# A change to a kernel

A Trainium2 kernel in raw Bass. Each change is traced through the code before it is run; then its result is given, and at the end why.

## The inputs

From the reference program:

~~~python
kernel_name = 'mk_perceiver_d4_seqx_r4_e7b688'
~~~

The reference program's inputs, by name, type and shape:

~~~text
x: float32 [32, 32, 256]
ctx_1024: float32 [32, 257, 256]
mask_BxS2_ff1: float32 [32, 257]
L0_xattn_wq: float32 [256, 256]
L0_xattn_wk: float32 [256, 256]
L0_xattn_wv: float32 [256, 256]
L0_xattn_ln_gamma: float32 [256]
L0_xattn_ln_beta: float32 [256]
L0_xattn_dense_w: float32 [256, 256]
L0_xattn_dense_b: float32 [256]
L0_attn_W_Q: float32 [256, 256]
L0_attn_W_K: float32 [256, 256]
L0_attn_W_V: float32 [256, 256]
L0_attn_W_O: float32 [256, 256]
L0_ffn_scale: float32 [256]
L0_ffn_centroids: float32 [8, 256]
L0_ffn_up_w: float32 [8, 256, 1024]
L0_ffn_down_w: float32 [8, 512, 256]
L1_xattn_ln_g: float32 [256]
L1_xattn_ln_b: float32 [256]
L1_xattn_cln_g: float32 [256]
L1_xattn_cln_b: float32 [256]
L1_xattn_Wq: float32 [256, 1024]
L1_xattn_Wkv: float32 [256, 128]
L1_xattn_Wo: float32 [1024, 256]
L1_xattn_Wff1: float32 [256, 2048]
L1_xattn_Wff2: float32 [1024, 256]
L1_attn_W_attn: float32 [1536, 256]
L1_attn_W_proj: float32 [256, 1024]
L1_ffn_gate_w: float32 [8, 256]
L1_ffn_gate_b: float32 [8]
L1_ffn_w1: float32 [8, 256, 1024]
L1_ffn_b1: float32 [8, 1024]
L1_ffn_w3: float32 [8, 256, 1024]
L1_ffn_b3: float32 [8, 1024]
L1_ffn_w2: float32 [8, 512, 256]
L1_ffn_b2: float32 [8, 256]
L1_ffn_sw1: float32 [256, 1024]
L1_ffn_sb1: float32 [1024]
L1_ffn_sw3: float32 [256, 1024]
L1_ffn_sb3: float32 [1024]
L1_ffn_sw2: float32 [512, 256]
L1_ffn_sb2: float32 [256]
L2_xattn_Wq: float32 [256, 256]
L2_xattn_bq: float32 [256]
L2_xattn_Wk: float32 [256, 256]
L2_xattn_bk: float32 [256]
L2_xattn_Wv: float32 [256, 256]
L2_xattn_bv: float32 [256]
L2_xattn_Wo: float32 [256, 256]
L2_xattn_bo: float32 [256]
L2_attn_w_q: float32 [256, 256]
L2_attn_w_k: float32 [256, 64]
L2_attn_w_v: float32 [256, 64]
L2_attn_w_o: float32 [256, 256]
L2_ffn_gate_w: float32 [8, 256]
L2_ffn_expert_w: float32 [8, 256, 256]
L3_xattn_Wq: float32 [256, 512]
L3_xattn_Wkv: float32 [256, 1024]
L3_xattn_Wout: float32 [512, 256]
L3_xattn_gm: float32 [256]
L3_xattn_bm: float32 [256]
L3_xattn_gl: float32 [256]
L3_xattn_bl: float32 [256]
L3_attn_Wq: float32 [256, 256]
L3_attn_Wk: float32 [256, 256]
L3_attn_Wv: float32 [256, 256]
L3_attn_gq: float32 [16]
L3_attn_gk: float32 [16]
L3_attn_Wo: float32 [256, 256]
L3_attn_bo: float32 [256]
L3_attn_ln_w: float32 [256]
L3_attn_ln_b: float32 [256]
L3_ffn_Wg: float32 [256, 6]
L3_ffn_bg: float32 [6]
L3_ffn_W1: float32 [6, 256, 512]
L3_ffn_b1: float32 [6, 512]
L3_ffn_W2: float32 [6, 512, 256]
L3_ffn_b2: float32 [6, 256]
~~~

## The kernel

This version passes the check below. Parts that the changes do not touch are left out, as marked.

~~~python
from contextlib import ExitStack
import concourse.bass as bass
import numpy as np
from concourse import mybir
F32 = mybir.dt.float32
ALU = mybir.AluOpType
ACT = mybir.ActivationFunctionType
AX = mybir.AxisListType
P = 128
B, S, D = 32, 32, 256
CTX = 257
NT = B * S // P
# ... lines 13 to 16 left out
HALF = NT // 2
# ... lines 18 to 22 left out
class Core:
# ... lines 24 to 33 left out
        self.before = self.consts[:, 2 * P:2 * P + NT * NT].rearrange("p (a b) -> p a b", b=NT)
# ... lines 35 to 38 left out
        self.dve_step = Steps(self, "dve_step")
# ... lines 40 to 47 left out
        self.PS = es.enter_context(nc.psum_tensor("PS", [P, 8, 512], F32))
# ... lines 49 to 59 left out
        self.flip = Flip(self)
# ... lines 61 to 69 left out
    def keep_busy(self, bank, matmuls):
        for _ in range(matmuls):
            self.nc.tensor.matmul(self.PS[:, bank, 0:2 * P], self.ident, self.consts[:, 0:2 * P], start=True, stop=True)
# ... lines 73 to 142 left out
class Norm:
    def __init__(self, core):
        self.core, self.use = core, -1
# ... lines 146 to 150 left out
    def take(self, dve, written, tiles):
# ... lines 152 to 159 left out
        if tiles[-1] % HALF == HALF - 1:
# ... lines 161 to 164 left out
    def roots(self, act, use, half):
        c = self.core
        eps, scale = c.norms[use]
        tiles = slice(HALF * half, HALF * half + HALF)
        act.wait_ge(self.moments_done, 2 * use + half + 1)
        c.nc.scalar.activation(c.std[:, tiles], c.moments[:, tiles, 1], ACT.Sqrt, bias=eps, scale=scale).then_inc(self.std_done, 1)
    def shifts(self, dve, use, half):
        c, nc = self.core, self.core.nc
        tiles = slice(HALF * half, HALF * half + HALF)
# ... lines 174 to 199 left out
            every = ROWS_BY_ACT[0] + ROWS_BY_ACT[1]
            eng.wait_ge(self.rows_act, len(every) * self.use + every.index(t) + 1)
    def wait_rows(self, eng, half=1):
        self.wait_row(eng, ROWS_BY_ACT[half][-1])
        if half:
            self.wait_row(eng, ROWS_BY_DVE[-1])
class Flip:
    def __init__(self, core):
        self.core, self.use = core, 0
# ... lines 209 to 217 stand in the diff
            for t in range(HALF * half, HALF * half + HALF):
                if ch == 0:
                    wait_row(pe, t)
                last = nc.tensor.transpose(c.PS[:, 2 * half + ch, (t % HALF) * P:(t % HALF + 1) * P], src[:, t, ch * P:(ch + 1) * P], c.ident[:])
# ... lines 222 to 227 stand in the diff
        bank, to = c.PS[:, 2 * half, :], dst[:, 0, half * 512:(half + 1) * 512]
        if scale is None:
            last = nc.scalar.copy(to, bank)
        elif bias is None:
            last = nc.scalar.activation(to, bank, ACT.Copy, scale=scale[:, 0:1])
        else:
            last = nc.scalar.activation(to, bank, ACT.Identity, bias=bias[:, 0:1], scale=scale[:, 0:1])
        last.then_inc(self.copied_act, 1)
    def vector(self, dve, half, dst, scale=None, bias=None, nth=0):
        c, nc = self.core, self.core.nc
        dve.wait_ge(self.flipped, 4 * (self.use + nth) + 2 * half + 2)
        bank, to = c.PS[:, 2 * half + 1, :], dst[:, 1, half * 512:(half + 1) * 512]
        if scale is None:
            last = nc.vector.tensor_copy(to, bank)
        elif bias is None:
            last = nc.vector.tensor_scalar(to, bank, scale[:, 1:2], None, ALU.mult)
        else:
            last = nc.vector.tensor_scalar(to, bank, scale[:, 1:2], bias[:, 1:2], ALU.mult, ALU.add)
        last.then_inc(self.copied_dve, 1)
    def ready(self, eng, half=1, nth=0):
        eng.wait_ge(self.copied_act, 2 * (self.use + nth) + half + 1)
        eng.wait_ge(self.copied_dve, 2 * (self.use + nth) + half + 1)
def bcast(ap, axis, n):
# ... lines 251 to 260 stand in the diff
        self.QK, self.V = sb("QK", [P, NT, 2 * D]), sb("V", [P, NT, kv_heads * 16])
        self.raw = self.QK if kv_heads == 16 else sb("raw", [P, NT, self.width])
        self.Q, self.K = self.QK[:, :, 0:D], self.QK[:, :, D:2 * D]
        self.QT, self.K2 = sb("QT", [P, C, NT * P]), sb("K2", [P, C, B, 2, S])
        self.scores, self.probs, self.probsT = (two(n, [P, 16, S]) for n in ("scores", "probs", "probsT"))
        self.blocks = [sb(f"blocks{i}", [P, 16, TB, 17]) for i in range(3)]
        self.shared_blocks = kind != "softmax"
        self.top, self.inverse = two("top", [P, 16]), two("inverse", [P, 16])
        self.rows = two("rows", [P, 16, 16])
        self.qk_done, self.v_done = sem("qk_done"), sem("v_done")
        self.qk_copied, self.v_copied = sem("qk_copied"), sem("v_copied")
        self.summed, self.rooted, self.qk_rows = sem("summed"), sem("rooted"), sem("qk_rows")
# ... lines 273 to 279 left out
        nc, PS = self.core.nc, self.core.PS
# ... lines 281 to 286 left out
            if values:
                self.project_values(pe, xT_v, wv, (t,))
    def project_values(self, pe, xT, wv, tiles):
        nc, PS = self.core.nc, self.core.PS
        for t in tiles:
            if t >= 2:
                pe.wait_ge(self.v_copied, t - 1)
            for c in range(C):
                last = nc.tensor.matmul(PS[:, 6 + t % 2, 0:16 * self.kv_heads], xT[:, c, t * P:(t + 1) * P], wv[:, c, :], start=(c == 0), stop=(c == 1))
            last.then_inc(self.v_done, 1)
# ... lines 297 to 305 stand in the diff
                    last = nc.tensor.transpose(PS[:, 2 * n + c, (t % 4) * P:(t % 4 + 1) * P], rows[:, t, c * P:(c + 1) * P], self.core.ident[:])
                    if t % 4 == 3:
                        last.then_inc(self.turned, 1)
    def project_tensor(self, pe, xT, wqk, wv):
        flip = self.core.flip
        flip.ready(pe, 0)
        self.core.enter(pe)
        self.project(pe, xT, xT, wqk, wv, (0, 1))
        flip.tensor(pe, 1)
        self.project(pe, xT, xT, wqk, wv, (2, 3))
        flip.ready(pe, 1)
        self.project(pe, xT, xT, wqk, wv, range(HALF, NT))
# ... lines 318 to 322 left out
        nc, PS = self.core.nc, self.core.PS
# ... lines 324 to 331 left out
        nc, PS = self.core.nc, self.core.PS
# ... lines 333 to 336 left out
    def copy_values(self, act, t):
        act.wait_ge(self.v_done, t + 1)
        self.core.nc.scalar.copy(self.V[:, t, :], self.core.PS[:, 6 + t % 2, 0:16 * self.kv_heads]).then_inc(self.v_copied, 1)
    def copy_projections(self, act, side_of, squares=None, size=None, second_half=None, values_from=0, **root):
        nc, PS = self.core.nc, self.core.PS
        def roots(t):
            act.wait_ge(self.summed, t + 1)
            nc.scalar.activation(size[:, t, :], size[:, t, :], ACT.Sqrt, **root).then_inc(self.rooted, 1)
        for t in range(NT):
            act.wait_ge(self.qk_done, t + 1)
            bank = PS[:, 4 + t % 2, 0:self.width]
            done = nc.scalar.copy(self.raw[:, t, :], bank)
            if squares is not None:
                if t >= 2:
                    act.wait_ge(self.summed, t - 1)
                done = nc.scalar.activation(squares[t % 2][:], bank, ACT.Square)
# ... lines 353 to 374 left out
    def sum_squares(self, dve, t, squares, size):
        dve.wait_ge(self.qk_copied, t + 1)
        self.core.nc.vector.reduce_sum(size[:, t, :], squares[t % 2][:].rearrange("p (h d) -> p h d", d=16), AX.X).then_inc(self.summed, 1)
# ... lines 378 to 383 left out
    def attend_tensor(self, pe, wo):
        nc, PS, HT = self.core.nc, self.core.PS, self.core.HT
# ... lines 386 to 404 left out
                for g in range(4):
                    last = nc.tensor.matmul(out[32 * g:32 * (g + 1)], self.probsT[t % 2][:, 4 * n + g, :],
                                            self.blocks[t % 3][:, 4 * n + g].rearrange("p b d -> p (b d)"), start=True, stop=True)
            last.then_inc(self.out_done, 1)
        def proj(t):
            pe.wait_ge(self.out_copied, t + 1)
            if t % 2 == 0 and t >= 4:
                pe.wait_ge(self.added, t // 2 - 1)
            for c in range(C):
# ... lines 414 to 419 stand in the diff
        compare(0)
        for t in range(NT + 2):
            if t + 1 < NT:
                compare(t + 1)
            if 1 <= t <= NT:
                weigh(t - 1)
            if t >= 2:
                proj(t - 2)
    def attend_scalar(self, act, batch_of, gated=None):
        nc, PS = self.core.nc, self.core.PS
        def spread_values(t):
            if gated is not None:
                act.wait_ge(gated, t + 1)
            else:
                act.wait_ge(self.v_copied, t + 1)
# ... lines 435 to 476 left out
    def attend_gpsimd(self, pool, batch_of, factor=None, allowed=None, gated=None):
        nc = self.core.nc
        def last_block(t):
            pool.wait_ge(self.v_copied if gated is None else gated, t + 1)
# ... lines 481 to 498 left out
        nc, PS, X = self.core.nc, self.core.PS, self.core.X
# ... lines 500 to 551 left out
        self.core, self.at, self.pairs, self.rows_ready = core, at, pairs, rows_ready
# ... lines 553 to 586 left out
class Places:
    def __init__(self, core, es, name, experts, choices):
        self.core, self.E, self.K, self.T = core, experts, choices, choices * NT + experts - 1
        E, T = self.E, self.T
        sb = lambda x, shape, dt=F32: es.enter_context(core.nc.sbuf_tensor(f"{name}_{x}", shape, dt))
        self.ones = sb("ones", [P, P])
        self.tile_counts, self.before = sb("tile_counts", [P, NT, E]), sb("before", [P, NT, E])
# ... lines 594 to 610 left out
    def tensor(self, pe, chosen, chosen_done):
        nc, PS, n = self.core.nc, self.core.PS, NT * self.E
        pe.wait_ge(chosen_done, 1)
        rows = chosen[:].rearrange("p t e -> p (t e)")
        nc.tensor.matmul(PS[:, 4, 0:n], self.core.lower, rows, start=True, stop=True)
        nc.tensor.matmul(PS[:, 4, n:2 * n], self.ones[:], rows, start=True, stop=True).then_inc(self.counted, 1)
    def place_rows(self, dve, choices):
        nc, PS, E = self.core.nc, self.core.PS, self.E
# ... lines 619 to 621 left out
        by_tile = lambda bank: bank.rearrange("p (t e) -> p t e", e=E)
# ... lines 623 to 631 left out
        earlier = self.pairs[:, 1, :, 0:E]
# ... lines 633 to 641 left out
        nc, E, T = self.core.nc, self.E, self.T
# ... lines 643 to 679 left out
        nc, PS, N = self.core.nc, self.core.PS, self.K * NT
# ... lines 681 to 685 left out
        nc, PS, T, K = self.core.nc, self.core.PS, self.T, self.K
# ... lines 687 to 702 left out
class SortedExperts:
    def __init__(self, core, es, name, layer, kind, choices, shared=False):
        self.core, self.name, self.kind, self.layer = core, name, kind, layer
        self.E, self.K, self.S = EXPERTS[layer][0] - shared, choices, NT * shared
# ... lines 707 to 728 left out
        self.summed = sem("summed")
# ... lines 730 to 773 left out
    def nth(self, q, j):
# ... lines 775 to 778 left out
        S, T, places, dram = self.S, self.T, self.places, self.core.dram
        up_dram, down_dram = (dram[f"experts{self.layer}_{x}"].rearrange("e p n -> (e p) n") for x in ("up", "down"))
        for half in range(2):
# ... lines 782 to 797 left out
    def gather_rows(self, eng, parts):
        by_token = self.out_dram[0:self.K * NT * P, :].rearrange("(n p) d -> p n d", p=P)
        for n in range(self.N - RING, self.N):
            eng.wait_ge(self.stored[n % RING], 16 * self.nth(*divmod(n, RING)))
# ... lines 802 to 804 left out
        nc, S, T, places = self.core.nc, self.S, self.T, self.places
# ... lines 806 to 826 left out
    def tensor(self, pe, xT, between=lambda n: None):
        nc, PS, S, U = self.core.nc, self.core.PS, self.S, self.units
        def flip_rows(q, j):
            n = RING * q + j
            at_least(pe, self.copied, n - S)
            pe.wait_ge(self.rows_loaded[j], 16 * self.nth(q, j))
# ... lines 833 to 835 left out
        def up(q, j, shared):
            n = RING * q + j
            w = self.shared if shared else self.weights[j]
            if not shared:
                pe.wait_ge(self.up_in[j], 16 * self.nth(q, j))
                pe.wait_ge(self.copied, n + (1 - S))
            for u in range(U):
                if U == 2:
                    at_least(pe, (self.gate_done, self.hidden_done)[u], n)
                    bank, mats = 2 * u, [w[key][:, :, 512 * u:512 * (u + 1)] for key in ("up1", "up3")]
                else:
                    at_least(pe, self.hidden_done, n - (RING - 1))
                    bank, mats = 2 * j, [w["up"][:, :, a:a + 512] for a in range(0, w["up"].shape[2], 512)]
                for a, mat in enumerate(mats):
                    for m in range(4):
                        for c in range(C):
                            x = xT[:, c, bass.ds(n * P, P)] if shared else self.xT[j][:, c, :]
                            done = nc.tensor.matmul(PS[:, bank + a, m * P:(m + 1) * P], mat[:, c, m * P:(m + 1) * P], x, start=(c == 0), stop=(c == 1))
                done.then_inc(self.up_done, 1)
        def down(q, j, shared):
# ... lines 856 to 859 left out
            if not shared:
                pe.wait_ge(self.down_in[j], 16 * self.nth(q, j))
# ... lines 862 to 873 left out
        def finish():
            if self.kind == "swiglu":
                self.core.keep_busy(5, 5)
            down(*divmod(self.N - 1, RING), False)
        self.over(pe, lambda: S or flip_rows(0, 0), turn, finish)
        if self.K == 2:
            self.core.keep_busy(5, 12)
            self.sum_pairs(pe)
    def sum_pairs(self, pe):
        nc, PS = self.core.nc, self.core.PS
# ... lines 884 to 895 left out
        nc, PS, S = self.core.nc, self.core.PS, self.S
# ... lines 897 to 931 left out
    def vector(self, dve, between=lambda n: None, final=False):
        nc, PS, X, S, step = self.core.nc, self.core.PS, self.core.X, self.S, self.core.dve_step
        def copy_out(q, j, shared):
# ... lines 935 to 940 left out
            if not isinstance(n, int) or n >= S + RING:
                dve.wait_ge(self.stored[j], 16 * (self.nth(q, j) - 1))
# ... lines 943 to 979 left out
        for g in range(NT // 2):
# ... lines 981 to 988 left out
            if final:
                done.then_inc(self.summed, 1)
# ... lines 991 to 1003 left out
    nc, PS, n = core.nc, core.PS, wg.shape[2]
# ... lines 1005 to 1008 left out
    for half in range(2):
# ... lines 1010 to 1031 left out
        self.core = core
# ... lines 1033 to 1112 left out
    def tensor(self, pe):
        nc = self.core.nc
        pe.wait_ge(self.ready, 1)
        for k, of in enumerate((self.rstd, self.shift)):
            for h in range(2):
                done = nc.tensor.transpose(self.core.PS[0:B, 6, (2 * k + h) * P:(2 * k + h + 1) * P], of[:, :, h], self.core.ident[:])
        done.then_inc(self.rows_flipped, 1)
        for c in range(C):
            done = nc.tensor.transpose(self.core.PS[:, 7, c * B:(c + 1) * B], self.last[:, c * P:(c + 1) * P], self.core.ident[0:B, 0:B])
        done.then_inc(self.flipped, 1)
def l0_cross(core, load_next):
    nc, PS, norm, dve_step, act_step = core.nc, core.PS, core.norm, core.dve_step, core.act_step
# ... lines 1125 to 1128 left out
    HALF = NT // 2
# ... lines 1130 to 1139 left out
    with ExitStack() as es:
# ... lines 1141 to 1191 left out
        def _(pool):
# ... lines 1193 to 1200 left out
            def normalise_x(half):
                for t in range(HALF * half, HALF * half + HALF):
# ... lines 1203 to 1224 left out
        def _(pe):
# ... lines 1226 to 1260 left out
            def flip(half, done):
                for c in range(C):
                    for t in range(HALF):
                        last = nc.tensor.transpose(PS[:, 6 + c, t * P:(t + 1) * P], core.H[:, HALF * half + t, c * P:(c + 1) * P], core.ident[:])
                    last.then_inc(done, 1)
            def flip_x(half):
                pe.wait_ge(x_rows, HALF * half + HALF)
# ... lines 1268 to 1270 left out
            def queries(half):
# ... lines 1272 to 1275 left out
                for n in range(HALF):
                    t = HALF * half + n
# ... lines 1278 to 1282 left out
            def flip_queries(half):
                pe.wait_ge(q_rows, HALF * half + HALF)
# ... lines 1285 to 1289 left out
            def attend(t):
                pe.wait_ge(q_copied, 2 * (t // HALF) + 2)
# ... lines 1292 to 1300 left out
            def flip_attention(half, tiles):
                pe.wait_ge(att_rows, tiles[-1] + 1)
                for c in range(C):
                    for t in tiles:
                        last = nc.tensor.transpose(PS[:, 6 + c, (t % HALF) * P:(t % HALF + 1) * P], core.H[:, t, c * P:(c + 1) * P], core.ident[:])
                    if tiles[-1] == HALF * half + HALF - 1:
                        last.then_inc(att_flipped, 1)
            def flip_rows(half):
                bank = 4 * half
                for c in range(C):
                    pe.wait_ge(turned, 2 * half + c + 1)
                    for n in range(2):
                        for h in range(2):
                            to = PS[:, bank + n, :].rearrange("p (b c g h s) -> p c h g b s", c=C, g=PAIRS, h=2, s=2)
# ... lines 1315 to 1318 left out
            def bias(bank):
                nc.tensor.matmul(PS[:, bank, :].rearrange("p (t d) -> p t d", d=D), core.ident, bcast(dense_b, 1, 2), start=True, stop=False)
            def project(pair, bank):
                for n in range(2):
                    t = 2 * pair + n
                    for c in range(C):
                        last = nc.tensor.matmul(PS[:, bank, n * D:(n + 1) * D], core.HT[:, c, t * P:(t + 1) * P], dense[:, c, :],
# ... lines 1326 to 1382 left out
            core.keep_busy(0, 4)
        @block.scalar
        def _(act):
# ... lines 1386 to 1420 left out
            def query_roots(half):
                h = slice(HALF * half, HALF * half + HALF)
                nc.scalar.activation(qstd[:, h], qss[:, h], ACT.Sqrt, bias=core.eps6, scale=1.0 / D).then_inc(q_std, 1)
            def out_squares(pair, bank):
                act.wait_ge(out_done, pair + 1)
                for n in range(2):
                    t = 2 * pair + n
                    last = nc.scalar.activation(wide_sq[:, t, :], PS[:, bank, n * D:(n + 1) * D], ACT.Square, accum_out=oss[:, t:t + 1])
# ... lines 1429 to 1494 left out
        def _(dve):
# ... lines 1496 to 1537 left out
            def scale_query(t):
                if t % HALF == 0:
                    half = t // HALF
                    h = slice(HALF * half, HALF * half + HALF)
                    dve.wait_ge(q_std, half + 1)
                    dve_step(dve, nc.vector.reciprocal(qrstd[:, h], qstd[:, h]))
                nc.vector.scalar_tensor_tensor(core.H[:, t, :], PS[:, 6 + t % HALF // 2, (t % 2) * D:(t % 2 + 1) * D],
# ... lines 1545 to 1563 left out
            def add_out(pair, bank):
# ... lines 1565 to 1567 left out
                for n in range(2):
                    t = 2 * pair + n
                    last = nc.vector.scalar_tensor_tensor(core.H[:, t, :], PS[:, bank, n * D:(n + 1) * D], orstd[:, t:t + 1], gamma, ALU.mult, ALU.mult)
# ... lines 1571 to 1629 left out
            for pair, bank in enumerate((2, 3, 6, 7)):
                norm.take(dve, add_out(pair, bank), (2 * pair, 2 * pair + 1))
                if pair == 2:
                    norm.early_vector(dve)
def l0_self(core, load_next):
    nc, norm, flip, dve_step = core.nc, core.norm, core.flip, core.dve_step
# ... lines 1636 to 1638 left out
    with ExitStack() as es:
        at = SelfAttention(core, es, "l0a", "softmax", 16.0 ** -0.5)
        def pairs(rows):
            return rows.rearrange("p (h d two) -> p two h d", d=8, two=2)
        rotation = Rotation(core, es, at, pairs, cos, sin, at.qk_copied)
        block = core.block
        @block.sync
        def _(sp):
            core.enter(sp)
# ... lines 1648 to 1654 stand in the diff
        @block.gpsimd
        def _(pool):
            pool.wait_ge(core.weights_in[1], 16)
            at.set_ones(pool, batch_of)
            at.attend_gpsimd(pool, batch_of)
        @block.scalar
        def _(act):
            flip.scalar(act, 0, core.HT)
            norm.scalar(act)
# ... lines 1664 to 1685 left out
def l0_feed_forward(core, load_next):
    nc, PS, norm, flip, dve_step = core.nc, core.PS, core.norm, core.flip, core.dve_step
    E = EXPERTS[2][0]
    w = core.arena(2)
    cent, scale, number, scale_of = w.take(C, E), w.take(D), w.take(E), w.take(C)
    with ExitStack() as es:
# ... lines 1692 to 1709 left out
        def _(pool):
            pool.wait_ge(core.weights_in[2], 16)
            for half in range(2):
                tiles = slice(HALF * half, HALF * half + HALF)
                norm.wait_rows(pool, half)
                nc.gpsimd.tensor_tensor(R[:, tiles, :], core.H[:, tiles, :], bcast(scale, 1, HALF), ALU.mult).then_inc(scaled, 1)
            ex.places.name_rows(pool)
            pool.wait_ge(skips_done, 1)
            for t in range(NT):
                done = nc.gpsimd.tensor_scalar(core.X[:, t, :], core.X[:, t, :], more[:, t:t + 1], less[:, t:t + 1], ALU.mult, ALU.add)
            done.then_inc(skipped, 1)
# ... lines 1721 to 1728 stand in the diff
                nc.tensor.matmul(PS[:, 4, NT * E:NT * E + E], ones[:], cent2[:, c, :], start=(c == 0), stop=(c == 1))
            router_tensor(core, pe, XT, centm2, dist_done)
            ex.places.tensor(pe, gate, gate_done)
            core.keep_busy(7, 10)
            ex.places.find_tensor(pe, ex.gathered)
            core.keep_busy(7, 8)
            ex.tensor(pe, XT)
            core.keep_busy(0, 28)
        @block.scalar
        def _(act):
# ... lines 1739 to 1743 left out
            for t in range(NT):
                act.wait_ge(scaled, t // HALF + 1)
# ... lines 1746 to 1783 left out
def l1_cross(core, load_next):
    nc, PS, norm, flip, dve_step, cn = core.nc, core.PS, core.norm, core.flip, core.dve_step, core.ctx_norm
# ... lines 1786 to 1794 left out
    with ExitStack() as es:
# ... lines 1796 to 1816 left out
        kv_done, kv_scaled, odd_in, v_done, v_copied = sem("kv_done"), sem("kv_scaled"), [sem("odd_in0"), sem("odd_in1")], sem("v_done"), sem("v_copied")
# ... lines 1818 to 1848 left out
        def _(pool):
            nc.gpsimd.memset(mean_of[:], 1.0 / D)
            pool.wait_ge(core.weights_in[3], 16)
            for c in range(C):
                done = nc.gpsimd.tensor_scalar(scaled_kv[:, c, :], wkv[:, c, :], cln_g[:, c:c + 1], None, ALU.mult)
            done.then_inc(scaled_done, 1)
            for b in range(B):
                for n in range(2):
                    pool.wait_ge(total_done, 2 * b + n + 1)
                    p = probs[b % 2][:, 2 * n:2 * n + 2, 0:KEYS]
# ... lines 1859 to 1865 stand in the diff
            for c in range(C):
                done = nc.tensor.matmul(PS[:, 7, 0:2 * DH], mean_of[:], scaled_kv[:, c, :], start=(c == 0), stop=(c == 1))
            done.then_inc(mean_done, 1)
            flip.ready(pe, 0)
            for n in range(2 * HB):
                half, o = divmod(n, HB)
                if n == 2:
                    flip.tensor(pe, 1)
                if n == HB:
                    flip.ready(pe, 1)
# ... lines 1876 to 1903 left out
            def keys_values(b):
                pe.wait_ge(ctxT_in[b % 2], 16 * (b // 2 + 1))
                if b:
                    pe.wait_ge(v_copied, b)
# ... lines 1908 to 1936 left out
            def weigh(b):
                pe.wait_ge(v_copied, b + 1)
# ... lines 1939 to 1976 left out
            for b in range(B):
# ... lines 1978 to 1982 left out
                if b == B - 2:
                    pe.wait_ge(v_copied, B)
# ... lines 1985 to 2037 left out
        def _(dve):
# ... lines 2039 to 2064 left out
            def copy_values(b):
# ... lines 2066 to 2070 left out
                nc.vector.tensor_tensor(V[b % 3][:], PS[:, 6, 0:2 * P].rearrange("p (h e) -> p h e", h=2)[:, :, DH:P], bcast(less_V[:, b, :], 1, 2), ALU.add).then_inc(v_copied, 1)
# ... lines 2072 to 2129 left out
def l1_self(core, load_next):
    nc, PS, norm, flip = core.nc, core.PS, core.norm, core.flip
# ... lines 2132 to 2142 left out
    with ExitStack() as es:
# ... lines 2144 to 2167 left out
        @block.gpsimd
        def _(pool):
            pool.wait_ge(core.weights_in[4], 16)
            for i in range(2):
                last = nc.gpsimd.tensor_copy(blocks[i][:, :, :, 16], bcast(batch_of, 1, 16))
            last.then_inc(ones_set, 1)
            for n in range(PAIRS):
                pool.wait_ge(topped, n + 1)
                s = scores[n % 2][:].rearrange("p i h k -> p (i h) k")
# ... lines 2177 to 2183 stand in the diff
            def copied(m):
                pe.wait_ge(block_act, ACT_OF[m])
                if DVE_OF[m]:
                    pe.wait_ge(block_dve, DVE_OF[m])
            def project(m):
                half, (what, at) = kind_of(m)
                if m >= BLOCKS:
                    copied(m - 1)
                elif m >= 4:
                    copied(m - 4)
                bank = PS[:, bank_of(m), :]
                if what == "values":
                    for t in (at, at + 1):
                        for c in range(C):
                            done = nc.tensor.matmul(bank[:, (t % 2) * D:(t % 2 + 1) * D], core.HT[:, c, t * P:(t + 1) * P], wv[:, c, :],
                                                    start=(c == 0), stop=(c == 1))
                else:
                    weight = wk if what == "keys" else wq
                    for c in range(C):
                        done = nc.tensor.matmul(bank, weight[:, c, at * P:(at + 1) * P], core.HT[:, c, half * 512:(half + 1) * 512], start=(c == 0), stop=(c == 1))
# ... lines 2204 to 2269 left out
        def copy_block(eng, m, multiply, copy, copied):
            half, (what, at) = kind_of(m)
            eng.wait_ge(block_done, m + 1)
            bank = PS[:, bank_of(m), :]
            if what == "keys":
                for j in range(4):
                    done = multiply(K4[:, at, half * (B // 2):(half + 1) * (B // 2), j, :], bank.rearrange("p (b k) -> p b k", k=S), quarter_of[:, j:j + 1])
            elif what == "queries":
                done = copy(QT[:, at, half * 512:(half + 1) * 512], bank)
            else:
                done = copy(V[:, at:at + 2, :].rearrange("p t d -> p (t d)"), bank)
# ... lines 2281 to 2383 left out
def l1_feed_forward(core, load_next):
    nc, PS, norm, flip, dve_step = core.nc, core.PS, core.norm, core.flip, core.dve_step
    E = EXPERTS[5][0] - 1
    w = core.arena(5)
    wg, bg, number = w.take(C, E), w.take(E), w.take(E)
    with ExitStack() as es:
# ... lines 2390 to 2402 left out
            sp.dma_start(shared_b2[:], core.dram["experts5_down"][E, :, 4 * D:5 * D]).then_inc(shared_b2_in, 16)
            load_next(sp)
            ex.load(sp, core.H, norm.wait_rows)
        @block.gpsimd
        def _(pool):
            ex.places.name_rows(pool)
            pool.wait_ge(shared_b2_in, 16)
            norm.wait_rows(pool)
            nc.gpsimd.tensor_tensor(core.X[:], core.X[:], bcast(shared_b2[:], 1, NT), ALU.add).then_inc(shared_out, 1)
# ... lines 2412 to 2419 stand in the diff
            pe.wait_ge(core.shared_in, 32)
            def between(n):
                if n == 0:
                    ex.places.tensor(pe, chosen, chosen_done)
                elif n == 4:
                    ex.places.find_tensor(pe, ex.gathered)
            ex.tensor(pe, core.HT, between)
        @block.scalar
        def _(act):
# ... lines 2429 to 2482 left out
def l2_cross(core, load_next):
    nc, PS, norm, flip, dve_step = core.nc, core.PS, core.norm, core.flip, core.dve_step
# ... lines 2485 to 2492 left out
    with ExitStack() as es:
# ... lines 2494 to 2507 left out
        k_done, v_done, k_copied, v_copied = (sem(n) for n in ("k_done", "v_done", "k_copied", "v_copied"))
# ... lines 2509 to 2536 left out
        def _(pool):
            pool.wait_ge(core.weights_in[6], 16)
            nc.gpsimd.tensor_scalar(q_scale[:], half_of, -scale, None, ALU.mult).then_inc(q_scale_set, 1)
            pool.wait_ge(q_scale_set, 1)
            nc.gpsimd.tensor_tensor(q_bias[:], bcast(bq, 2, 2), bcast(q_scale[:], 1, C), ALU.mult).then_inc(q_bias_set, 1)
            pool.wait_ge(core.x_in, 16)
            norm.wait_rows(pool)
            nc.gpsimd.tensor_tensor(core.X[:], core.X[:], bcast(bo, 1, NT), ALU.add).then_inc(x_shifted, 1)
            for b in range(B):
                for n in range(2):
                    pool.wait_ge(total_done, 2 * b + n + 1)
                    p = probs[b % 2][:, 2 * n:2 * n + 2, 0:2 * P]
# ... lines 2549 to 2555 stand in the diff
                last = nc.tensor.matmul(PS[0:B, 7, 0:D], last_tokens[:, c, :], wv[:, c, :], start=(c == 0), stop=(c == 1))
            last.then_inc(last_v_done, 1)
            for n in range(4):
                half, o = divmod(n, 2)
                if n == 2:
                    flip.tensor(pe, 1)
                if o == 0:
                    flip.ready(pe, half)
                for c in range(C):
                    last = nc.tensor.matmul(PS[:, n, :], wq[:, c, o * P:(o + 1) * P], core.HT[:, c, half * 512:(half + 1) * 512],
                                            start=(c == 0), stop=(c == 1))
                last.then_inc(q_done, 1)
            def keys_values(b):
# ... lines 2569 to 2579 left out
                elif b:
                    pe.wait_ge(v_copied, b)
# ... lines 2582 to 2596 left out
            def flip_probs(b):
                pe.wait_ge(probs_done, 2 * b + 2)
                if b == 0:
                    pe.wait_ge(k_copied, 6)
                    pe.wait_ge(v_copied, 3)
                for half in range(2):
                    if half and b + 1 < B:
                        pe.wait_ge(v_copied, b + 2)
# ... lines 2605 to 2696 left out
        def _(dve):
# ... lines 2698 to 2711 left out
            def copy_values(b):
# ... lines 2713 to 2717 left out
                nc.vector.tensor_tensor(V[b % 3][:], PS[:, 5, :].rearrange("p (k d) -> p k d", k=2), bcast(V_last[:, b, :], 1, 2), ALU.subtract).then_inc(v_copied, 1)
# ... lines 2719 to 2768 left out
def l2_self(core, load_next):
    nc, norm, flip, dve_step = core.nc, core.norm, core.flip, core.dve_step
# ... lines 2771 to 2776 left out
    with ExitStack() as es:
        at = SelfAttention(core, es, "l2a", "capped", cap, KV_HEADS)
        at.tanh_scale = 16.0 ** -0.5 / cap
        squares = [core.sb(f"l2a_squares{i}", [P, HEADS * 16], es) for i in range(2)]
        size = core.sb("l2a_size", [P, NT, HEADS], es)
        normed = core.sem("l2a_normed")
        def pairs(rows):
            return rows.rearrange("p (h two d) -> p two h d", two=2, d=8)
        rotation = Rotation(core, es, at, pairs, cos, sin, normed)
        block = core.block
        @block.sync
        def _(sp):
            core.enter(sp)
# ... lines 2790 to 2796 stand in the diff
        @block.gpsimd
        def _(pool):
            pool.wait_ge(core.weights_in[7], 16)
            at.set_ones(pool, batch_of)
            at.attend_gpsimd(pool, batch_of, allowed=allowed)
        @block.scalar
        def _(act):
            flip.scalar(act, 0, core.HT)
            norm.scalar(act)
# ... lines 2806 to 2834 left out
def l2_feed_forward(core, load_next):
    nc, PS, norm, flip, dve_step = core.nc, core.PS, core.norm, core.flip, core.dve_step
    E = 8
    w = core.arena(8)
    experts, wg, number = w.take(C, E * D), w.take(C, E), w.take(E)
    with ExitStack() as es:
        sb = lambda n, shape: core.sb("l2f_" + n, shape, es)
        scores, gate = sb("scores", [P, NT, E]), sb("gate", [P, NT, E])
        best, place = sb("best", [P, NT]), sb("place", [P, NT])
        routed = core.sem("l2f_routed")
        expert_done, summed = core.sem("l2f_expert_done"), core.sem("l2f_summed")
        block = core.block
        @block.sync
        def _(sp):
            core.enter(sp)
# ... lines 2850 to 2856 stand in the diff
                for c in range(C):
                    last = nc.tensor.matmul(PS[:, t, :], core.HT[:, c, t * P:(t + 1) * P], experts[:, c, columns], start=(c == 0), stop=(c == 1))
                last.then_inc(expert_done, 1)
            for t in range(NT):
                if t == 0:
                    flip.ready(pe, 0)
                if t == 2:
                    flip.ready(pe, 1)
                pe.wait_ge(summed, t + 1)
                pair_of_experts(t, slice(0, 2 * D))
                if t == 0:
                    flip.tensor(pe, 1)
                if t < 4:
                    for u in ((0, 1), (2, 3), (4, 5), (6, 7))[t]:
                        last = route_tile(core, u, core.HT, wg)
                    if t == 3:
                        last.then_inc(routed, 1)
            with pe.Fori(0, E // 2 - 1) as i:
                for t in range(NT):
                    pe.wait_ge(summed, i * NT + (NT + t + 1))
                    pair_of_experts(t, bass.ds(i * (2 * D) + 2 * D, 2 * D))
        @block.scalar
        def _(act):
            flip.scalar(act, 0, core.HT)
            norm.scalar(act)
            flip.scalar(act, 1, core.HT)
            core.enter(act)
            norm.load_table(act)
            norm.early_scalar(act)
        @block.vector
        def _(dve):
            flip.vector(dve, 0, core.HT)
            dve.sem_inc(summed, 4)
            norm.vector(dve)
# ... lines 2891 to 2897 left out
            dve.sem_inc(summed, 4)
            first_best(core, dve, scores, number, best, place, gate)
            def add_pair(i, half):
                tiles = range(HALF * half, HALF * half + HALF)
                for t in tiles:
                    dve.wait_ge(expert_done, i * NT + (t + 1))
                    bank = PS[:, t, :].rearrange("p (e d) -> p e d", e=2)
                    step = nc.vector.scalar_tensor_tensor(core.X[:, t, :], bank[:, 0, :], gate[:, t, bass.ds(2 * i, 1)], core.X[:, t, :], ALU.mult, ALU.add)
                dve_step(dve, step)
                for t in tiles:
                    bank = PS[:, t, :].rearrange("p (e d) -> p e d", e=2)
                    step = nc.vector.scalar_tensor_tensor(core.X[:, t, :], bank[:, 1, :], gate[:, t, bass.ds(2 * i + 1, 1)], core.X[:, t, :],
                                                          ALU.mult, ALU.add)
                    step.then_inc(summed, 1)
            with dve.Fori(0, E // 2 - 1) as i:
# ... lines 2913 to 2915 left out
                dve.wait_ge(summed, i * NT + 2 * NT)
                dve_step.leave(E // 2 - 1)
            add_pair(E // 2 - 1, 0)
            dve.wait_ge(summed, (E // 2 + 1) * NT - HALF)
            norm.take(dve, None, range(HALF))
            add_pair(E // 2 - 1, 1)
            norm.early_vector(dve)
            dve.wait_ge(summed, (E // 2 + 1) * NT)
            norm.take(dve, None, range(HALF, NT))
def l3_cross(core, load_next):
    nc, PS, norm, flip, cn = core.nc, core.PS, core.norm, core.flip, core.ctx_norm
# ... lines 2927 to 2935 left out
    with ExitStack() as es:
# ... lines 2937 to 2963 left out
        def _(sp):
# ... lines 2965 to 2979 left out
                sp.dma_start(rest[DH * c:DH * c + 1, :, :], last_dram[:, c * P:(c + 1) * P].unsqueeze(0)).then_inc(rest_in, 16)
            sp.wait_ge(affine_done, 1)
            for f in range(TB):
                for c in range(C):
                    sp.dma_start(rest[DH * c + 1:DH * c + REST, :, :].rearrange("q (t f) d -> q f t d", f=TB)[:, f], core.H[f * S:(f + 1) * S, :, c * P:(c + 1) * P]).then_inc(rest_in, 16)
            for b in range(2, B):
                sp.wait_ge(keys_done, b - 1)
                load_transposed(b)
                sp.wait_ge(hat_done, b - 1)
# ... lines 2989 to 2995 stand in the diff
            for n in range(2 * M):
                half, m = divmod(n, M)
                if n == 2:
                    flip.tensor(pe, 1)
                if n == M:
                    flip.ready(pe, 1)
                if n >= 4:
                    pe.wait_ge(q_copied, n - 3)
                for c in range(C):
# ... lines 3005 to 3256 left out
def l3_self(core, load_next):
    nc, norm, flip, dve_step = core.nc, core.norm, core.flip, core.dve_step
# ... lines 3259 to 3263 left out
    with ExitStack() as es:
        at = SelfAttention(core, es, "l3a", "resonance", sharp)
# ... lines 3266 to 3271 left out
        normed_done, rooted_again = core.sem("l3a_normed_done"), core.sem("l3a_rooted_again")
        std_again = core.sb("l3a_std_again", [P, NT], es)
        shift_set = core.sem("l3a_shift_set")
        products_done, gates_done, gated = core.sem("l3a_products_done"), core.sem("l3a_gates_done"), core.sem("l3a_gated")
        biased = core.sem("l3a_biased")
        block = core.block
        @block.sync
        def _(sp):
            core.enter(sp)
# ... lines 3281 to 3287 stand in the diff
            at.project_values(pe, core.HT, wv, range(HALF))
            flip.tensor(pe, 1)
            for half in range(2):
                flip.tensor(pe, half, at.Q, lambda eng, t: eng.wait_ge(normed_done, t + 1), 1)
            flip.ready(pe, 1)
            flip.ready(pe, 0, 1)
            at.project(pe, at.QT, core.HT, wqk, wv, range(HALF), False)
            flip.ready(pe, 1, 1)
            at.project(pe, at.QT, core.HT, wqk, wv, range(HALF, NT))
# ... lines 3297 to 3314 left out
        def _(act):
# ... lines 3316 to 3319 left out
            for t in range(HALF):
# ... lines 3321 to 3325 left out
            at.copy_projections(act, side_of, squares, size, values_from=HALF)
# ... lines 3327 to 3331 left out
        def _(dve):
# ... lines 3333 to 3345 left out
            for t in range(NT + 2):
# ... lines 3347 to 3355 left out
                if t >= 2:
# ... lines 3357 to 3360 left out
                    dve.wait_ge(at.v_copied, u + 1)
# ... lines 3362 to 3368 left out
def l3_feed_forward(core, load_next):
    nc, PS, norm, flip, dve_step = core.nc, core.PS, core.norm, core.flip, core.dve_step
    E = EXPERTS[11][0]
    w = core.arena(11)
    wg, bg, number = w.take(C, E), w.take(E), w.take(E)
    with ExitStack() as es:
# ... lines 3375 to 3384 left out
        def _(sp):
            core.enter(sp)
            load_next(sp)
            ex.load(sp, core.H, norm.wait_rows)
            for g in range(NT // 2):
                rows = slice(2 * g * P, 2 * (g + 1) * P)
                sp.wait_ge(ex.summed, g + 1)
                sp.dma_start(core.dram["out"][rows, :].rearrange("(t p) d -> p t d", p=P), core.X[:, 2 * g:2 * g + 2, :]).then_inc(out_stored, 16)
            sp.wait_ge(out_stored, 16 * (NT // 2))
        @block.gpsimd
        def _(pool):
            ex.places.name_rows(pool)
# ... lines 3397 to 3404 stand in the diff
            core.keep_busy(5, 6)
            ex.places.tensor(pe, chosen, chosen_done)
            core.keep_busy(0, 18)
            ex.places.find_tensor(pe, ex.gathered)
            core.keep_busy(7, 8)
            ex.tensor(pe, core.HT)
        @block.scalar
        def _(act):
            norm.scalar(act)
            flip.scalar(act, 0, core.HT)
# ... lines 3415 to 3461 left out
        core = Core(nc, es, dram)
# ... lines 3463 to 3571 left out
~~~

## The check

Each version is built for the chip and then run in the instruction-level simulator with its race detector on. The run must end, and the outputs must be finite and agree with the reference within bounds. A version can fail by a data race, a semaphore race, a deadlock, NaN or inf, wrong values, a read of memory that it has not written, or a refusal by the build. The simulator fills memory that was never written with NaN and refuses most reads of bytes that still belong to an earlier tile. The race detector takes semaphore waits and drains, with what follows from them, as order. Queue order serves between TensorE's matmuls and transposes, except in the row-tile case below; on another engine it does not order a compute instruction's write after an earlier compute instruction's read, whatever the distance. It also counts as data races, when nothing orders them, two engines on one PSUM bank and 32-partition quadrant, reads included; two matmuls from different row tiles of one tiling mode into one bank and quadrant; and two Pool instructions in which different Q7 cores both read or both write the same 16 partitions, the cores being counted from each operand's start partition. A wait on an engine's compute instruction covers its earlier compute instructions. Most reads of SBUF or PSUM bytes last written under another tensor's name are refused, padding included.

## Change 1, to the kernel above

~~~diff
--- before.py
+++ after.py
@@ -209,9 +209,11 @@
         self.flipped = core.sem("flipped")
         self.copied_act = core.sem("flip_copied_act")
         self.copied_dve = core.sem("flip_copied_dve")
-    def tensor(self, pe, half, src=None, wait_row=None, nth=0):
+    def tensor(self, pe, half, src=None, wait_row=None, nth=0, idle=(4, 0, 0)):
         c, nc = self.core, self.core.nc
         src, wait_row = c.H if src is None else src, wait_row or c.norm.wait_row
+        bank, ahead, behind = idle
+        c.keep_busy(bank, ahead)
         if nth:
             self.ready(pe, half, nth - 1)
         for ch in range(C):
@@ -222,6 +224,7 @@
             last.then_inc(self.flipped, 1)
         if half == 0 and nth == 0:
             pe.drain().then_inc(c.left, 1)
+        c.keep_busy(bank, behind)
     def scalar(self, act, half, dst, scale=None, bias=None, nth=0):
         c, nc = self.core, self.core.nc
         act.wait_ge(self.flipped, 4 * (self.use + nth) + 2 * half + 1)
@@ -251,10 +254,12 @@
     shape = list(ap.shape)
     shape.insert(axis, n)
     return ap.unsqueeze(axis).to_broadcast(shape)
+IDLE = {"l0a": (0, 0, 0, 0, 3, 0, 2, 0, 3), "l2a": (0, 0, 1, 3, 4, 2, 2, 2, 3), "l3a": (0, 0, 0, 0, 12, 0, 0, 3, 5)}
 class SelfAttention:
     def __init__(self, core, es, name, kind, scale, kv_heads=16):
         self.core, self.name, self.kind, self.scale = core, name, kind, scale
         self.kv_heads, self.heads, self.width = kv_heads, 16 + kv_heads, (16 + kv_heads) * 16
+        self.idle = IDLE[name]
         sb = lambda n, shape: core.sb(f"{name}_{n}", shape, es)
         two = lambda n, shape: [sb(f"{n}{i}", shape) for i in range(2)]
         sem = lambda n: core.sem(f"{name}_{n}")
@@ -297,9 +302,14 @@
     def turn_tensor(self, pe, half):
         nc, PS = self.core.nc, self.core.PS
         if half:
+            pe.wait_ge(self.v_copied, NT - 1)
+            self.core.keep_busy(6, self.idle[4])
             pe.wait_ge(self.half_copied_act, 1)
             pe.wait_ge(self.half_copied_dve, 1)
         for t in range(4 * half, 4 * half + 4):
+            if t % 4 and self.idle[t]:
+                pe.wait_ge(self.v_copied, NT - 1)
+                self.core.keep_busy(6, self.idle[t])
             pe.wait_ge(self.qk_rows, t + 1)
             for n, rows in enumerate((self.Q, self.K)):
                 for c in range(C):
@@ -414,6 +424,7 @@
                 last = nc.tensor.matmul(PS[:, 6 + t // 2 % 2, (t % 2) * D:(t % 2 + 1) * D], HT[:, c, t * P:(t + 1) * P], wo[:, c, :],
                                         start=(c == 0), stop=(c == 1))
             last.then_inc(self.proj_done, 1)
+        self.core.keep_busy(6, self.idle[NT])
         pe.wait_ge(self.half_copied_act, 2)
         pe.wait_ge(self.half_copied_dve, 2)
         pe.wait_ge(self.v_copied, NT)
@@ -1648,7 +1659,7 @@
             load_next(sp)
         @block.tensor
         def _(pe):
-            flip.tensor(pe, 0)
+            flip.tensor(pe, 0, idle=(4, 2, 2))
             pe.wait_ge(core.weights_in[1], 16)
             at.project_tensor(pe, core.HT, wqk, wv)
             at.attend_tensor(pe, wo)
@@ -1721,8 +1732,8 @@
             ex.move_rows(pool)
         @block.tensor
         def _(pe):
-            flip.tensor(pe, 0)
-            flip.tensor(pe, 1)
+            flip.tensor(pe, 0, idle=(4, 1, 2))
+            flip.tensor(pe, 1, idle=(4, 0, 3))
             core.enter(pe)
             pe.wait_ge(dist_ready, 1)
             for c in range(C):
@@ -1859,7 +1870,7 @@
                     nc.gpsimd.tensor_tensor(p, p, bcast(total[b % 2][:, 2 * n:2 * n + 2], 2, KEYS), ALU.mult).then_inc(probs_done, 1)
         @block.tensor
         def _(pe):
-            flip.tensor(pe, 0)
+            flip.tensor(pe, 0, idle=(4, 0, 4))
             core.enter(pe)
             pe.wait_ge(core.weights_in[3], 16)
             pe.wait_ge(scaled_done, 1)
@@ -2177,7 +2188,7 @@
                 nc.gpsimd.tensor_tensor(s, s, bcast(top[n % 2][:].rearrange("p i h -> p (i h)"), 2, S), ALU.subtract).then_inc(shifted, 1)
         @block.tensor
         def _(pe):
-            flip.tensor(pe, 0)
+            flip.tensor(pe, 0, idle=(7, 0, 2))
             pe.wait_ge(core.weights_in[4], 16)
             flip.ready(pe, 0)
             core.enter(pe)
@@ -2412,8 +2423,8 @@
             ex.move_rows(pool)
         @block.tensor
         def _(pe):
-            flip.tensor(pe, 0)
-            flip.tensor(pe, 1)
+            flip.tensor(pe, 0, idle=(4, 0, 3))
+            flip.tensor(pe, 1, idle=(4, 0, 3))
             core.enter(pe)
             pe.wait_ge(core.weights_in[5], 16)
             router_tensor(core, pe, core.HT, wg, routed)
@@ -2549,7 +2560,7 @@
                     nc.gpsimd.tensor_tensor(p, p, bcast(total[b % 2][:, 2 * n:2 * n + 2], 2, 2 * P), ALU.mult).then_inc(probs_done, 1)
         @block.tensor
         def _(pe):
-            flip.tensor(pe, 0)
+            flip.tensor(pe, 0, idle=(4, 1, 1))
             core.enter(pe)
             pe.wait_ge(core.weights_in[6], 16)
             for c in range(C):
@@ -2790,7 +2801,7 @@
             load_next(sp)
         @block.tensor
         def _(pe):
-            flip.tensor(pe, 0)
+            flip.tensor(pe, 0, idle=(4, 2, 2))
             pe.wait_ge(core.weights_in[7], 16)
             at.project_tensor(pe, core.HT, wqk, wv)
             at.attend_tensor(pe, wo)
@@ -2850,7 +2861,7 @@
             load_next(sp)
         @block.tensor
         def _(pe):
-            flip.tensor(pe, 0)
+            flip.tensor(pe, 0, idle=(3, 0, 2))
             core.enter(pe)
             pe.wait_ge(core.weights_in[8], 16)
             def pair_of_experts(t, columns):
@@ -2989,7 +3000,7 @@
                 load_natural(b)
         @block.tensor
         def _(pe):
-            flip.tensor(pe, 0)
+            flip.tensor(pe, 0, idle=(3, 3, 2))
             core.enter(pe)
             pe.wait_ge(core.weights_in[9], 16)
             flip.ready(pe, 0)
@@ -3281,7 +3292,7 @@
             load_next(sp)
         @block.tensor
         def _(pe):
-            flip.tensor(pe, 0)
+            flip.tensor(pe, 0, idle=(4, 0, 2))
             pe.wait_ge(core.weights_in[10], 16)
             flip.ready(pe, 0)
             core.enter(pe)
@@ -3397,8 +3408,8 @@
             ex.move_rows(pool)
         @block.tensor
         def _(pe):
-            flip.tensor(pe, 0)
-            flip.tensor(pe, 1)
+            flip.tensor(pe, 0, idle=(4, 1, 2))
+            flip.tensor(pe, 1, idle=(4, 0, 3))
             core.enter(pe)
             pe.wait_ge(core.weights_in[11], 16)
             router_tensor(core, pe, core.HT, wg, routed)
~~~

### Trace

1. The hunks in order.
 - `Flip.tensor` gains `idle=(4, 0, 0)`. It calls `c.keep_busy(bank, ahead)` as its first action and `c.keep_busy(bank, behind)` as its last. Each call is matmuls into `PS[:, bank, 0:256]` on all 128 partitions, reading `ident` and `consts[:, 0:256]`.
 - `IDLE` and `self.idle` are plain Python tables of nine counts per attention.
 - `turn_tensor` gains waits on `v_copied` for NT - 1 = 7 and filler into bank 6 of `idle[4]` matmuls. It also adds fillers before tiles with `t % 4` nonzero.
 - `attend_tensor` gains `keep_busy(6, idle[NT])` before three existing waits.
 - Call sites: l0_self (4,2,2); l0_feed_forward (4,1,2) and (4,0,3); l1_cross (4,0,4); l1_self (7,0,2); l1_feed_forward (4,0,3) twice; l2_cross (4,1,1); l2_self (4,2,2); l2_feed_forward (3,0,2); l3_cross (3,3,2); l3_self (4,0,2); l3_feed_forward (4,1,2) and (4,0,3).

2. Is the filler matmul legal? It is the existing `keep_busy`: 256 fp32 columns, half of one 2 KiB bank, `start=True, stop=True`. `consts` and `ident` are already used by earlier PE work such as `core.keep_busy(0, 4)` in l0_cross. No new SBUF or PSUM allocation appears, and a call with count 0 emits nothing. So the default tuple adds no matmul.

3. Bank 6 in `turn_tensor`. Values go to `PS[:, 6 + t % 2, ...]`, so tiles 0, 2, 4, 6 use bank 6 and 1, 3, 5, 7 use bank 7. `copy_values` increments `v_copied` once per tile. At 7, tiles 0 to 6 are copied, so bank 6 has had its last value read (tile 6) and only bank 7 may be live. The bound NT - 1 is exact for bank 6.

4. Can that wait deadlock? The value matmuls need `v_copied >= t - 1` and stand in `project`, or in `project_values(..., range(HALF))` for l3a, ahead of attention as far as printed. The printed ACT loop in `copy_projections` waits on `qk_done` and `summed`. Its value-copy lines and the call site of `turn_tensor` are left out, so their exact place is not established. No printed line makes the first seven copies depend on a turn.

5. `keep_busy(6, self.idle[NT])` runs with l0a 3, l2a 3, l3a 5. If the second `turn_tensor` precedes it on PE, 7 was already reached there and bank 6 is free. Later bank-6 writes are `proj` matmuls from the same engine, and the PSUM page of the Trainium skill has matmuls complete in program order. The l3_self gate lines, 3297 to 3314, are left out.

6. The `behind` matmuls follow `wait_row(pe, t)` for t = 0..3 or 4..7, and the transposes. In l2_feed_forward they write bank 3 after half 0 (banks 0, 1) and before half 1 writes banks 2, 3. The flip readers of half 0 touch only banks 0 and 1, so that call does not disturb the flip itself. The drain that raises `c.left` precedes the filler, and the filler reads only constants.

7. The `ahead` matmuls differ: they are issued before `wait_row`, so nothing from the new layer holds them. Sites with `ahead > 0` are l0_self 2, l0_feed_forward 1, l2_cross 1, l2_self 2, l3_cross 3, l3_feed_forward 1. For each, the question is whether PE already waited for the last reader of the bank in the previous layer.
 - l0_self, bank 4: after l0_cross, whose `add_out` banks are 2, 3, 6, 7. Bank 4 was used in `flip_rows`; the waits before `project` are partly left out.
 - l0_feed_forward and l3_feed_forward: the last `proj` waits `out_copied`, after which banks 6 and 7 hold the last live data. The bank choice of `out` is left out.
 - l2_cross and l2_self: predecessor bank use is partly left out.
 - l3_cross, bank 3: the predecessor l2_feed_forward is printed, and is traced next.

8. In l2_feed_forward, `pair_of_experts(t, ...)` writes `PS[:, t, :]`, one bank per tile, and increments `expert_done`. E = 8, so `pe.Fori(0, E // 2 - 1)` runs i = 0, 1, 2. The wait is `summed >= i * NT + (NT + t + 1)`.
 - DVE adds 4 + 4 = 8 by `sem_inc`, then 1 per tile per pass, so after pass p, tile t, `summed` is 8 + 8p + t + 1.
 - First trip, i = 0, t = 0: wait 9, which is pass 0, tile 0 read.
 - Middle trip, i = 1, t = 3: wait 20 = 8 + 8 + 4, pass 1, tile 3 read.
 - Last trip, i = 2: t = 3 waits 28 and writes the final pair's result to bank 3. t = 7 waits 32 and writes bank 7.
 PE therefore leaves the layer knowing only `summed >= 32`, the end of pass 2.

9. Who still reads bank 3? `add_pair(E // 2 - 1, 0)` is pass 3, tiles 0 to 3. At t = 3 it waits `expert_done >= 28` and runs `scalar_tensor_tensor` on `bank[:, 0, :]`, columns 0 to 255 of bank 3. Then, after `dve_step`, it reads `bank[:, 1, :]`. That second read takes `summed` to 36. The pass starts only after `dve.wait_ge(summed, i * NT + 2 * NT)`, 32 on the last trip.

10. Does anything make PE wait for 36 before its next matmul? The printed PE block ends with the Fori loop. In l3_cross its first line is `flip.tensor(pe, 0, idle=(3, 3, 2))`, whose first action is `c.keep_busy(3, 3)`. `core.enter(pe)` comes after it, `self.ready` is skipped since nth = 0, and `wait_row` is inside the transpose loop. The first wait tying PE to pass 3 is thus behind the three fillers.

11. Might a barrier between layers close it? The printed hand-over is `pe.drain().then_inc(c.left, 1)` inside the next layer's flip, with `core.enter` on each engine but Pool. Each layer takes the same `core.block`. A drain on PE orders PE only, and it too stands after the fillers. No printed line makes PE wait for DVE.

12. The consequence: PE writes bank 3, columns 0 to 255, on all four quadrants while DVE may be reading the same bytes. The filler could also replace expert 6's product before the add. The PSUM page of the Trainium skill says TensorE writing and VectorE reading one bank and quadrant need a semaphore. The `behind` 2 in l3_cross is different: `norm.take(dve, None, range(HALF))` follows `dve.wait_ge(summed, 36)`, so rows 0 to 3 cover bank 3.

13. Forecast: the added waits and bank-6 fillers look sound on the printed lines. The fault to be met is the unordered write of bank 3 at the head of l3_cross against DVE's last `add_pair`, present in the order relation whatever the timing. Wrong values would be only its possible result, so a data race should be reported first.

Verdict before the run: it fails with a data race (chance of passing: 6 in 100).

### Result

The version failed with a data race.

~~~text
PsumBankConflict: PSUM bank conflict (core 0): DVE READ(PS) and the earlier PE WRITE(PS) both use PSUM bank 3, partitions 0-31, and nothing orders them: the earlier instruction is PE instruction #7478 and engine DVE is only synchronized with PE instructions through #7468.
Prior Instruction I-17524 :  PE Matmult out=[dt.float32@PS_set+1536:[[4096, 128], [1, 256]]] in=[dt.float32@consts_set:[[473, 128], [1, 256]], dt.float32@consts_set:[[473, 128], [1, 128]]] start_tensor_calc=True stop_tensor_calc=True tile_size=(128, 128) tile_position=(0, 0) 
Current Instruction I-17288 : DVE TensorScalarPtr wait:S[l2f_expert_done]>=28 out=[dt.float32@X_set+768:[[2048, 128], [1, 256]]] in=[dt.float32@PS_set+1536:[[4096, 128], [1, 256]], dt.float32@l2f_gate_set+30:[[64, 128], [1, 1]], dt.float32@X_set+768:[[2048, 128], [1, 256]]] op0=AluOpType.mult reverse0=False op1=AluOpType.add reverse1=False apply_transpose=False is_tensor_scalar_addr=False is_scalar_tensor_tensor=True is_tensor_tensor_scan=False negate_second_output=False  update:S[dve_step]++1
~~~

## Trying a fix

Steps 8 to 12 found this fault: `PS_set+1536` is bank 3, PE #7478 is a `keep_busy(3, 3)` filler, and the DVE read behind `l2f_expert_done` 28 is tile 3 of the last `add_pair`. A repair must hold PE until `summed` reaches 36.

~~~diff
--- before.py
+++ after.py
@@ -2887,4 +2887,5 @@
                     pe.wait_ge(summed, i * NT + (NT + t + 1))
                     pair_of_experts(t, bass.ds(i * (2 * D) + 2 * D, 2 * D))
+            pe.wait_ge(summed, (E // 2 + 1) * NT - HALF)
         @block.scalar
         def _(act):
~~~

With E = 8, NT = 8 and HALF = 4 the wait is for 36, reached only after both reads of bank 3. PE has already issued the last products, so DVE can get there without PE, and its later increments follow in order. All three leading fillers stay. The remaining risk lies after this point: bank 4 in l3_self and l3_feed_forward, and bank 6 beside the left-out gate lines of l3_self. Chance of passing: 82 in 100.

The patched version passed the check.

The run confirms that no unordered pair is left at bank 3 and that the wait does not deadlock; the patched version was not run on a chip. The patch cures the fault and keeps every filler, giving up only their overlap with the last `add_pair` on tiles 0 to 3. "A repair must hold PE until `summed` reaches 36" is too strong. It holds for a repair that keeps the leading fillers in bank 3; fillers in bank 0 would need only 33, and with an `ahead` of 0 no new wait would be needed for this fault. The risks forecast at banks 4 and 6 did not show.

## Why change 1 failed

The deciding rule, from the message and the PSUM page of the Trainium skill: a TensorE write and a VectorE read of one bank and quadrant need an order. In the earlier passing kernel the first PE writes of `l3_cross` came after `wait_row`, which follows `norm.take` behind 36.

On a chip. With nothing ordering the two, a filler with `start=True` may overwrite expert 6's product before it is added, or the accesses may collide; neither was run on a chip.

The trace in hindsight. The forecast was right. Steps 8 to 10 decided it, and 9, 20, 28, 32 and 36 hold when recounted, as does `expert_done >= 28`. Steps 4, 5 and 7 rested partly on left-out lines and said so. The run settles bank 3 at `l3_cross`. The `ahead` calls at the other layers and the bank 6 waits stand unchanged in the patched version, so the check accepts them there. The trace named no second fault, and none showed.

To carry over. When filler matmuls are put ahead of a layer's first wait, find the last read or write by another engine of that PSUM bank in the quadrants that the fillers write. Check that the fillers are ordered after that access, by a wait for the value it reaches or by a wait for something that follows it. A wait for the pass before it is not enough.
